# A change to a kernel

A Trainium2 kernel in raw Bass. Each change is traced through the code before it is run; then its result is given, and at the end why.

## The inputs

The reference program's inputs, by name, type and shape:

~~~text
L0_attn_a_x: float32 [8, 256, 128]
L0_attn_a_Mq: float32 [128, 512]
L0_attn_a_Mk: float32 [128, 512]
L0_attn_a_Mv: float32 [128, 128]
L0_attn_b_wq: float32 [128, 128]
L0_attn_b_w_down: float32 [128, 64]
L0_attn_b_wk_up: float32 [64, 128]
L0_attn_b_wv_up: float32 [64, 128]
L0_attn_b_wo: float32 [128, 128]
L0_ffn_w_gate: float32 [128, 8]
L0_ffn_b_gate: float32 [8]
L0_ffn_W1: float32 [8, 128, 512]
L0_ffn_b1: float32 [8, 512]
L0_ffn_W2: float32 [8, 512, 128]
L0_ffn_b2: float32 [8, 128]
~~~

## The kernel

This version passes the check below. Parts that the changes do not touch are left out, as marked.

~~~python
from contextlib import ExitStack
import numpy as np
import concourse.bass as bass
from concourse import mybir
ALU = mybir.AluOpType
ACT = mybir.ActivationFunctionType
AX = mybir.AxisListType
F32 = mybir.dt.float32
BF16 = mybir.dt.bfloat16
I32 = mybir.dt.int32
U32 = mybir.dt.uint32
P = 128
D = 128
B = 8
T = 256
NT = B * T // P
EPS = 1e-5
HA = 8
KA = 64
VA = D // HA
RT = T // HA
SCALE_A = 1.0 / 8.0
# ... lines 23 to 28 stand in the diff
HB = 16
DB = D // HB
LAT = 64
PAGE = 32
NPG = T // PAGE
SCALE_B = float(1.0 / np.sqrt(np.float32(DB)))
MASKED = -1e30
class Chain:
    def __init__(self, eng, sem):
        self.eng, self.sem, self.base, self.k = eng, sem, 0, 0
    def inc(self, ins):
        ins.then_inc(self.sem, 1)
        self.k += 1
    def wait(self):
        self.eng.wait_ge(self.sem, self.base + self.k)
# ... lines 44 to 48 left out
def build(nc, x_in, Mq_in, Mk_in, Mv_in, wq_in, wdown_in, wkup_in, wvup_in, wo_in,
          wg_in, bg_in, W1_in, b1_in, W2_in, b2_in, cst_in, sel_in, out, xs_dram):
    with ExitStack() as ctx:
        def sb(name, shape, dt=F32):
            return ctx.enter_context(nc.sbuf_tensor(name, shape, dt))
        def sem(name):
            return ctx.enter_context(nc.semaphore(name))
        x = sb("x", [P, NT, D])
        xnb = sb("xnb", [P, 2, 2, D])
        xnT = sb("xnT", [D, NT + 2, P])
# ... lines 59 to 63 left out
        ident = const("ident")
        stat = sb("stat", [P, 2, 2, 6])
        mv = sb("mv", [P, 2, 2, 2])
        rstd = sb("rstd", [P, 2, 2])
        consts = sb("consts", [P, 2, 2])
        Mq = sb("Mq", [D, HA * KA])
        Mk = sb("Mk", [D, HA * KA])
        Mv = sb("Mv", [D, HA * VA])
        xb = sb("xb", [D, 2, T])
        QT = sb("QT", [P, 2, HA, P])
        KT = sb("KT", [P, 2, 2, 4, HA, RT])
        Va = sb("Va", [P, 2, 2, HA * VA])
        E = sb("E", [P, 4, 2, 2, T])
        nmax = sb("nmax", [P, 4, 4])
        den = sb("den", [P, 4, 4])
# ... lines 79 to 87 stand in the diff
        zeros = sb("zeros", [P, D])
        lg = sb("lg", [P, 2, NE])
        lmax = sb("lmax", [P, 2])
        lsub = sb("lsub", [P, NT, NE])
        lexp = sb("lexp", [P, NT, NE])
        route_p = sb("route_p", [P, 2, NT])
        cand = sb("cand", [P, 2, NE])
        cmax = sb("cmax", [P, 2])
        onehot = sb("onehot", [P, 2, NE])
        pair = sb("pair", [P, NE])
        sofar = sb("sofar", [P, NE])
# ... lines 99 to 101 left out
        mine = sb("mine", [P, 2, NE])
        pos_f = sb("pos_f", [P, 2])
        pos = sb("pos", [P, NT], U32)
        posb = sb("posb", [P, 2, 2], U32)
        past = sb("past", [P, SLOTS, NE])
        expert_f = sb("expert_f", [P, SLOTS])
        expert = sb("expert", [P, SLOTS], I32)
        skip = sb("skip", [P, NE])
        skipped = sb("skipped", [P, SLOTS, NE])
        row_f = sb("row_f", [P, SLOTS])
# ... lines 112 to 118 stand in the diff
        sel = sb("sel", [P, HB, P], BF16)
        identb = sb("identb", [P, P], BF16)
        wq = sb("wq", [D, HB * DB])
        wdown = sb("wdown", [D, LAT])
        wkv = sb("wkv", [LAT, 2 * D])
        wo = sb("wo", [D, D])
        latT = sb("latT", [LAT, T])
        turn = sb("turn", [P, 2, 2, 2, D])
        rest = sb("rest", [P, 2, 2, D])
        rest2 = sb("rest2", [P, 2, 2, D])
# ... lines 129 to 143 left out
        kT = KT[:, :, :, :, :, :].rearrange("p a h s j i -> p (a h s j i)").bitcast(BF16).rearrange(
            "p (a n h t) -> p a n h t", a=2, h=2, t=T)
        Eb = E[:, :, :, :, :].rearrange("p s h c q -> p (s h c q)")[:, 0:2 * 3 * 512].rearrange(
            "p (a k c) -> p a k c", a=2, c=512)
        pb = [ctx.enter_context(nc.psum_tensor(f"bank{i}", [P, 512], F32)) for i in range(4)]
        S4 = ctx.enter_context(nc.psum_tensor("S4", [P, 4, 512], F32))
        S = [S4[:, 0:2, :], S4[:, 2:4, :]]
        loaded = sem("loaded")
        x_loaded = [sem(f"x_loaded{g}") for g in range(4)]
        stored = sem("stored")
# ... lines 154 to 160 stand in the diff
        a_evd = sem("a_evd")
        a_eva = sem("a_eva")
        a_scores = sem("a_scores")
        a_max = sem("a_max")
        a_exp = sem("a_exp")
        a_rden = sem("a_rden")
        a_vs = sem("a_vs")
        a_av = sem("a_av")
        a_ot = sem("a_ot")
        a_f = sem("a_f")
        a_x = sem("a_x")
# ... lines 172 to 180 stand in the diff
              ("const", "chain0", "zero", "xb", "p1", "latT", "turnq", "p2", "turnk", "v", "vb", "chain", "split", "rep", "tq", "qT", "tk",
               "kT", "kTa", "s", "max", "mchain", "ms", "mt", "mT", "st", "exp", "pv", "ot", "on", "rsum", "att",
               "at", "attT", "y", "x")}
        b_loaded = sem("b_loaded")
        sel_loaded = sem("sel_loaded")
        w_loaded = sem("w_loaded")
# ... lines 187 to 192 stand in the diff
            for u in range(2):
                mask = const(name)[:, 16 * u:16 * u + 16].unsqueeze(1).unsqueeze(1).to_broadcast([P, 2, HB, 16])
                copies.append((t[:, :, u, :, 48:64], mask))
        copies.append((identb[:, :], ident))
        def own(n, c):
            return n == 3 or (n == 1 and isinstance(c, int) and c >= B - 2)
        def normed(n, c, p):
            if own(n, c):
                return yg[:, 2 * c:2 * c + 2, :]
            return xnb[:, p, :, :]
        def waits(eng, s, value):
            if not isinstance(value, int) or value > 0:
                eng.wait_ge(s, value)
        def live(tile):
            return not isinstance(tile, int) or 0 <= tile < SLOTS
        def there(b):
            return not isinstance(b, int) or 0 <= b < B
        def b_rounds(eng, round_):
            for b in (-1, 0):
                round_(b, b % 2)
            with eng.Fori(0, 2) as h:
# ... lines 214 to 220 left out
        def b_parts(eng, chain, p, k):
# ... lines 222 to 226 left out
            if k == 0:
                flat = [turn[:, j, :, :, :].rearrange("p i u c -> p (i u c)") for j in range(2)]
                chain.inc(eng.tensor_tensor(rest[:, :, :, :].rearrange("p i u c -> p (i u c)"), flat[0], flat[1], ALU.add))
            for i in range(2):
                if k == 0:
                    chain.inc(eng.tensor_tensor(part(i, 0), view(turn[:, 0, :, :, :], i), view(turn[:, 1, :, :, :], i),
                                                ALU.add))
                elif k == 1:
                    chain.inc(eng.tensor_tensor(part(i, 1), view(rest, i), part(i, 0), ALU.subtract))
                    chain.inc(eng.tensor_tensor(view(rest2, i), view(rest, i), part(i, 0), ALU.subtract))
# ... lines 237 to 254 stand in the diff
        def _(sp):
            for g in range(4):
                sp.dma_start(x[:, 4 * g:4 * g + 4, :], x_view[:, 4 * g:4 * g + 4, :]).then_inc(x_loaded[g], 16)
            sp.dma_start(cst[:, :], cst_in).then_inc(loaded, 16)
            sp.dma_start(Mq[:, :], Mq_in).then_inc(loaded, 16)
            sp.dma_start(Mk[:, :], Mk_in).then_inc(loaded, 16)
            sp.dma_start(Mv[:, :], Mv_in).then_inc(loaded, 16)
            sp.dma_start(yg[:, :, :], sel_in.rearrange("p (h k) -> p h k", h=HB)).then_inc(sel_loaded, 16)
            sp.dma_start(wq[:, :], wq_in).then_inc(b_loaded, 16)
            sp.dma_start(wdown[:, :], wdown_in).then_inc(b_loaded, 16)
            sp.dma_start(wkv[:, 0:D], wkup_in).then_inc(b_loaded, 16)
            sp.dma_start(wkv[:, D:2 * D], wvup_in).then_inc(b_loaded, 16)
# ... lines 267 to 294 stand in the diff
                sp.wait_ge(ffn[1]["x"], 2 * c + 2)
                sp.dma_start(out_view[:, 2 * c:2 * c + 2, :], x[:, 2 * c:2 * c + 2, :]).then_inc(stored, 16)
            sp.wait_ge(stored, 16 * B)
        def evacuate_a(eng, p, i, bank):
            copy = eng.tensor_copy if eng.engine == mybir.EngineType.DVE else eng.copy
            j0 = 4 * bank
            if i == 0:
                src = pb[bank][:, :].rearrange("p (j t) -> p j t", j=4)
                if eng.engine == mybir.EngineType.DVE:
                    return eng.tensor_scalar(QT[:, p, j0:j0 + 4, :], src, SCALE_A, None, ALU.mult)
                return eng.mul(QT[:, p, j0:j0 + 4, :], src, SCALE_A)
# ... lines 306 to 309 left out
                        dst = KT[64 * h:64 * h + 64, p, h, :, j0 + jj:j0 + 4:2, :].rearrange("p s m i -> p m s i")
                        last = copy(dst, src[:, :, h, :].rearrange("p m (s i) -> p m s i", s=4))
                return last
            src = pb[bank][:, 0:HA * 32].rearrange("p (j c d) -> p j c d", j=HA, c=2)
            last = copy(Va[:, p, :, :].rearrange("p c (j d) -> p j c d", d=VA), src)
            return last
        @block.vector
        def _(dve):
            def norm_stats(n, c, p):
                s = norm[n]
# ... lines 320 to 326 stand in the diff
            def norm_apply(n, c, p):
                s = norm[n]
                dve.wait_ge(s["rstd"], c + 1)
                if own(n, c):
                    if n == 1:
                        dve.wait_ge(copied, len(copies))
                elif isinstance(c, int) and c < 2:
                    if n > 0:
                        dve.wait_ge(norm[n - 1]["xt"], B)
                        if n == 2:
                            dve.wait_ge(ffn[0][f"scat{p}"], 16 * (NT // 2 - 2))
                else:
                    dve.wait_ge(s["xt"], c - 1)
                    if n % 2:
                        dve.wait_ge(ffn[n // 2][f"scat{p}"], (c - p) * 16)
                for u in range(2):
                    last = dve.tensor_scalar(normed(n, c, p)[:, u, :], x[:, bass.ds(c * 2 + u, 1), :].squeeze(1),
                                             mv[:, p, u, 0:1], rstd[:, p, u:u + 1], ALU.subtract, ALU.mult)
                last.then_inc(s["xn"], 1)
            def route_logits(n, c, p, bank):
                f = ffn[n]
                chain = Chain(dve, f["chain1"])
                chain.restart(c * 7)
                dve.wait_ge(f["logits"], c + 1)
                chain.link(dve.tensor_tensor(lg[:, :, :], bank[:, 0:2 * NE].rearrange("p (t e) -> p t e", e=NE),
                                             bg[:, :].unsqueeze(1).to_broadcast([P, 2, NE]), ALU.add))
                chain.link(dve.tensor_reduce(lmax[:, :], lg[:, :, :], AX.X, ALU.max))
                lmb = lmax[:, :].unsqueeze(2).to_broadcast([P, 2, NE])
                chain.inc(dve.tensor_tensor(lsub[:, bass.ds(c * 2, 2), :], lg[:, :, :], lmb, ALU.subtract))
                chain.link(dve.tensor_tensor(cand[:, :, :], lg[:, :, :], lmb, ALU.is_equal))
                chain.link(dve.tensor_tensor(cand[:, :, :], cand[:, :, :],
                                             const("order").unsqueeze(1).to_broadcast([P, 2, NE]), ALU.mult))
                chain.link(dve.tensor_reduce(cmax[:, :], cand[:, :, :], AX.X, ALU.max))
                chain.link(dve.tensor_tensor(onehot[:, :, :], cand[:, :, :],
                                             cmax[:, :].unsqueeze(2).to_broadcast([P, 2, NE]), ALU.is_equal))
                assert chain.k == 7
                dve.tensor_tensor(pair[:, :], onehot[:, 0, :], onehot[:, 1, :], ALU.add).then_inc(f["counts"], 1)
            def route_places(n, c, p, bank):
                f = ffn[n]
                chain = Chain(dve, f["chain2"])
                chain.restart(c * 5)
                dve.wait_ge(f["rank"], c + 1)
                chain.link(dve.tensor_tensor(place[:, 0, :], bank[:, 2 * NE:3 * NE], const("region"), ALU.add))
                chain.link(dve.tensor_tensor(place[:, 1, :], place[:, 0, :], onehot[:, 0, :], ALU.add))
                chain.link(dve.tensor_tensor(mine[:, :, :], place[:, :, :], onehot[:, :, :], ALU.mult))
                chain.link(dve.tensor_reduce(pos_f[:, :], mine[:, :, :], AX.X, ALU.add))
                last = dve.tensor_copy(pos[:, bass.ds(c * 2, 2)], pos_f[:, :])
                if not own(2 * n + 1, c):
                    last = dve.tensor_copy(posb[:, p, :], pos_f[:, :])
                last.then_inc(f["pos"], 1)
                chain.link(dve.tensor_tensor(sofar[:, :], sofar[:, :], pair[:, :], ALU.add))
# ... lines 378 to 399 left out
            def a_step(b, hp, p, lag, nxt):
                g = b * 4 + hp
                dve.wait_ge(a_scores, g + 1)
                dve.tensor_reduce(nmax[:, hp, :], S4[:, 2 * (hp % 2):2 * (hp % 2) + 2, :]
# ... lines 404 to 432 left out
                dve.tensor_copy(OT[:, :, :, q, :], pb[2][:, 0:128].rearrange("p (h j i) -> p h j i", h=2, j=2)
                                ).then_inc(a_ot, 1)
            def a_add(b, bank=pb[3]):
                dve.wait_ge(a_f, b + 1)
                xs = x[:, bass.ds(b * 2, 2), :]
                dve.tensor_tensor(xs, xs, bank[:, 0:256].rearrange("p (h c) -> p h c", h=2), ALU.add
                                  ).then_inc(a_x, 1)
            dve.wait_ge(a_zero, 2)
            for i in range(3):
                a_evacuate(0, 0, i)
# ... lines 443 to 449 stand in the diff
                for hp in range(4):
                    a_step(h * 2 + 4, hp, 0, True, True)
            for hp in range(4):
                a_step(7, hp, 1, True, False)
            a_recip(31, 3)
            norm_apply(1, 6, 0)
            a_outT(30, 2)
            route_logits(0, 5, 1, pb[3])
            a_outT(31, 3)
            route_places(0, 5, 1, pb[3])
# ... lines 460 to 467 left out
            def ffn_table(n):
# ... lines 469 to 471 left out
                dve.wait_ge(f["totals"], 1)
                link(dve.tensor_tensor(above[:, :, :], pb[3][:, 3 * NE:4 * NE].unsqueeze(2).to_broadcast([P, NE, NT]),
                                       const("steps").unsqueeze(1).to_broadcast([P, NE, NT]), ALU.is_gt))
                link(dve.tensor_reduce(tiles[:, 0, :], above[:, :, :], AX.X, ALU.add))
                link(dve.tensor_tensor_scan(tiles[:, 1, :], const("ones")[:, 0:NE], tiles[:, 0, :], 0.0,
                                            ALU.mult, ALU.add))
                chain.inc(dve.tensor_tensor(past[:, :, :],
                                            const("slots").unsqueeze(2).to_broadcast([P, SLOTS, NE]),
                                            tiles[:, 1, :].unsqueeze(1).to_broadcast([P, SLOTS, NE]), ALU.is_ge))
                link(dve.tensor_scalar(skip[:, :], tiles[:, 0, :], -float(P), float(REGION), ALU.mult, ALU.add))
                chain.inc(dve.tensor_reduce(expert_f[:, :], past[:, :, :], AX.X, ALU.add))
                link(dve.tensor_tensor(skipped[:, :, 0:NE - 1], past[:, :, 0:NE - 1],
                                       skip[:, 0:NE - 1].unsqueeze(1).to_broadcast([P, SLOTS, NE - 1]), ALU.mult))
                chain.inc(dve.tensor_scalar(expert[:, :], expert_f[:, :], float(NE - 1), None, ALU.min))
                link(dve.tensor_reduce(row_f[:, :], skipped[:, :, 0:NE - 1], AX.X, ALU.add))
                dve.scalar_tensor_tensor(out=row[:, :], in0=const("slots"), scalar=float(P), in1=row_f[:, :],
                                         op0=ALU.mult, op1=ALU.add).then_inc(f["table"], 1)
            def ffn_weights(n):
                f = ffn[n]
                chain = Chain(dve, f["chain"])
                chain.restart(9)
                dve.wait_ge(f["exp"], 2)
                chain.link(dve.tensor_reduce(route_p[:, 1, :], lexp[:, :, :], AX.X, ALU.add))
                chain.link(dve.reciprocal(route_p[:, 0, :], route_p[:, 1, :]))
# ... lines 496 to 502 stand in the diff
                        dve.wait_ge(f["xt"], s + 2)
                        waits(dve, f["h"], s)
# ... lines 505 to 523 stand in the diff
                for t in (2 * c, 2 * c + 1):
                    dve.scalar_tensor_tensor(out=x[:, t, :], in0=yg[:, t, :], scalar=route_p[:, 0, t:t + 1],
                                             in1=x[:, t, :], op0=ALU.mult, op1=ALU.add).then_inc(f["x"], 1)
            dve.wait_ge(ffn[0]["chain1"], 7 * B)
            dve.sem_inc(ffn[0]["exp"], 1)
            ffn_table(0)
            ffn_weights(0)
            ffn_tiles(0)
            def b_turn(b, i, src, done):
                dve.wait_ge(bs["latT"] if i == 0 else bs["v"], b + 1)
                cos = const("cos").rearrange("p (u d) -> p u d", u=2)
                sin = const("sin").rearrange("p (u r) -> p u r", u=2)
                for u in range(2):
                    v = src(u).rearrange("p (h d) -> p h d", d=DB)
                    o = [turn[:, k, i, u, :].rearrange("p (h d) -> p h d", d=DB) for k in range(2)]
                    c = cos[:, u, :].unsqueeze(1).to_broadcast([P, HB, DB])
                    sn = sin[:, u, 0:DB].unsqueeze(1).to_broadcast([P, HB, DB])
# ... lines 541 to 548 left out
            def b_repeat(b, p):
                dve.wait_ge(bs["split"], b + 1)
                waits(dve, bs["tk"], b * 2 - 2)
                for t, hi, mid in ((qs, (0, 1), (2, 3)), (ks, (0, 2), (1, 3))):
                    v = t[:, p, :, :, :].rearrange("p u h c -> p (u h) c")
                    dst = v[:, :, 8 * hi[1]:8 * hi[1] + 32].rearrange("p n (m d) -> p n m d", d=8)[:, :, 0:4:3, :]
                    dve.tensor_copy(dst, v[:, :, 0:8].unsqueeze(2).to_broadcast([P, 2 * HB, 2, 8]))
                    last = dve.tensor_copy(v[:, :, 8 * mid[1]:8 * mid[1] + 8], v[:, :, 8 * mid[0]:8 * mid[0] + 8])
                last.then_inc(bs["rep"], 1)
            def b_max(b, q):
                if q == 0:
                    waits(dve, bs["ms"], b)
# ... lines 561 to 566 left out
                dve.tensor_reduce(nm[:, 0, 4 * q:4 * q + 4], S4[:, 3, :].rearrange("p (h k) -> p h k", h=4),
                                  AX.X, ALU.max, negate=True).then_inc(bs["max"], 1)
            def b_normal(b, u):
# ... lines 570 to 573 left out
                waits(dve, bs["at"], b)
                dve.tensor_tensor(att[:, u, :].rearrange("p (h d) -> p h d", d=DB), o[:, :, 0:DB],
                                  rsum[:, u, :].unsqueeze(2).to_broadcast([P, HB, DB]), ALU.mult
# ... lines 577 to 585 left out
            def b_round(b, p):
# ... lines 587 to 621 left out
                if l:
                    dve.wait_ge(bs["at"], b)
# ... lines 624 to 630 left out
                if l:
                    dve.wait_ge(bs["y"], b)
                    xs = x[:, bass.ds((b - 1) * 2, 2), :]
                    dve.tensor_tensor(xs, xs, pb[1][:, 0:T].rearrange("p (u c) -> p u c", u=2), ALU.add
# ... lines 635 to 661 left out
            dve.sem_inc(bs["split"], 1)
# ... lines 663 to 668 left out
            dve.wait_ge(ffn[1]["chain1"], 7 * B)
            dve.sem_inc(ffn[1]["exp"], 1)
# ... lines 671 to 676 left out
        def _(act):
            def norm_out(n, c, p, bank):
                s = norm[n]
                act.wait_ge(s["xt"], c + 1)
# ... lines 681 to 684 left out
                else:
                    dst = xnT[:, 2 * c:2 * c + 2, :]
                act.copy(dst, bank[:, 0:T].rearrange("p (t c) -> p t c", t=2)).then_inc(s["xnT"], 1)
# ... lines 688 to 692 left out
            def a_step(b, hp, p, lag, nxt):
# ... lines 694 to 698 left out
                for h in range(2):
                    for c in range(2):
                        k = 2 * h + c
                        last = act.activation(E[:, hp, h, c, :], S[hp % 2][:, h, c * T:(c + 1) * T], ACT.Exp,
                                              bias=nmax[:, hp, k:k + 1], accum_out=den[:, hp, k:k + 1])
# ... lines 704 to 721 left out
            with act.Fori(0, 2) as h:
                for hp in range(4):
                    a_step(h * 2 + 3, hp, 1, True, True)
                for hp in range(4):
                    a_step(h * 2 + 4, hp, 0, True, True)
            for hp in range(4):
                a_step(7, hp, 1, True, False)
            def ffn_exp(n):
                f = ffn[n]
                act.wait_ge(f["exp"], 1)
# ... lines 732 to 750 stand in the diff
            ffn_tiles(0)
            def b_latent(b):
                act.wait_ge(bs["p1"], b + 1)
                waits(act, bs["p2"], b)
                act.copy(latT[:, :], pb[0][0:LAT, T:2 * T]).then_inc(bs["latT"], 1)
            def b_v(b, p):
                act.wait_ge(bs["p2"], b + 1)
                src = pb[0][:, :].rearrange("p (u i h d) -> p u i h d", u=2, i=2, d=DB)
                waits(act, bs["vb"], b - 1)
                act.copy(vst[:, p, :, :].rearrange("p u (h d) -> p u h d", d=DB), src[:, :, 1, :, :]).then_inc(bs["v"], 1)
# ... lines 761 to 768 left out
            def b_exp(b, q):
                act.wait_ge(bs["st"], b * 4 + q + 1)
                waits(act, bs["pv"], b * 4 + q - 1)
                act.activation(Eb[:, q % 2, :, :], S4[:, 0:3, :], ACT.Exp, scale=SCALE_B).then_inc(bs["exp"], 1)
# ... lines 773 to 801 left out
            def b_router(b, point):
                h = router_at(b, point)
                if h is not None:
# ... lines 805 to 814 left out
        def _(pool):
            pool.memset(zeros[:, :], 0.0).then_inc(pool_const, 1)
            pool.memset(consts[:, 0, :], EPS).then_inc(pool_const, 1)
            pool.memset(consts[:, 1, :], -0.5).then_inc(pool_const, 1)
            pool.memset(sofar[:, :], 0.0).then_inc(pool_const, 1)
            pool.memset(xnT[:, NT:NT + 2, :], 0.0).then_inc(pool_const, 1)
            pool.wait_ge(pool_const, 5)
            def inverse_deviation(n, c, p):
                s = norm[n]
                pool.wait_ge(s["mv"], c + 1)
                pool.tensor_tensor(rstd[:, p, :], mv[:, p, :, 1], consts[:, 0, :], ALU.add).then_inc(s["vareps"], 1)
                pool.wait_ge(s["vareps"], c + 1)
                pool.tensor_tensor(rstd[:, p, :], rstd[:, p, :], consts[:, 1, :], ALU.pow).then_inc(s["rstd"], 1)
# ... lines 828 to 834 stand in the diff
                                            in_=normed(2 * n + 1, c, p)[:, u, :], in_offset=None).then_inc(f[f"scat{p}"], 16)
            for c in range(3):
                inverse_deviation(0, c, c % 2)
                if c == 1:
                    pool.memset(KT[:, 1, :, :, :, :], 0.0).then_inc(a_zero, 1)
            pool.memset(Vb[:, :, :, :, :], 0.0).then_inc(bs["const"], 1)
            pool.memset(ms[:, :, :], 0.0).then_inc(bs["const"], 1)
            pool.wait_ge(bs["const"], 2)
            pool.memset(Vb[:, :, :, :, DB:DB + 1], 1.0).then_inc(bs["const"], 1)
            def a_stage(b, p):
                pool.tensor_tensor(xb[:, p, :].rearrange("p (u t) -> p u t", u=2), xnT[:, bass.ds(b * 2, 2), :],
                                   zeros[:, :].unsqueeze(1).to_broadcast([P, 2, P]), ALU.add).then_inc(a_xb, 1)
            def a_values(g, q, p, reuse):
# ... lines 848 to 850 left out
                v = Va[:, p, :, :].unsqueeze(1).to_broadcast([P, 2, 2, HA * VA])
                r = rden[:, q, :].rearrange("p (h c) -> p h c", h=2).unsqueeze(3).to_broadcast([P, 2, 2, HA * VA])
                pool.tensor_tensor(vs[:, q, :, :, :], v, r, ALU.mult).then_inc(a_vs, 1)
            def a_batch(b, p, lag, ahead):
                for hp in range(4):
                    if hp == 0:
                        pool.wait_ge(a_evd, b * 3 + 3)
                    if hp == (3 if isinstance(b, int) and b < 3 else 0) and ahead:
                        pool.wait_ge(a_proj, b * 5 + 5)
                        if isinstance(b, int):
                            pool.wait_ge(norm[0]["xnT"], b + 3)
# ... lines 862 to 872 left out
            with pool.Fori(0, 2) as h:
# ... lines 874 to 882 left out
            pool.wait_ge(ffn[0]["totals"], 1)
            pool.memset(sofar[:, :], 0.0).then_inc(pool_const, 1)
            def gather(n, c):
                f = ffn[n]
                for t in (2 * c, 2 * c + 1):
                    pool.indirect_dma_start(out=yg[:, t, :], out_offset=None, in_=xs_dram,
                                            in_offset=bass.IndirectOffsetOnAxis(pos[:, t:t + 1], 0)
                                            ).then_inc(gathered[c], 16)
            def all_out(n):
                f = ffn[n]
                pool.wait_ge(f["out0"], 16 * ((SLOTS + 1) // 2))
                pool.wait_ge(f["out1"], 16 * (SLOTS // 2))
# ... lines 895 to 900 left out
            def b_stage(b, p):
                pool.tensor_tensor(xb[:, p, :].rearrange("p (u t) -> p u t", u=2), xnT[:, bass.ds(b * 2, 2), :],
                                   zeros[:, :].unsqueeze(1).to_broadcast([P, 2, P]), ALU.add).then_inc(bs["xb"], 1)
            def b_split(b, p):
# ... lines 905 to 910 left out
                waits(pool, bs["tk"], b * 2 - 2)
# ... lines 912 to 914 left out
                pool.sem_inc(bs["split"], 1)
            def b_maxima(b):
# ... lines 917 to 919 left out
                waits(pool, bs["mt"], b)
                parts = ms[:, :, 0:3 * HB].rearrange("p u (h k) -> p u h k", k=3)
                chain.link(pool.tensor_tensor(
                    parts[:, :, :, 0], nm[:, :, :], zeros[:, 0:2 * HB].rearrange("p (u h) -> p u h", u=2), ALU.add))
# ... lines 924 to 926 left out
                pool.sem_inc(bs["ms"], 1)
            def b_place_v(b, p):
                pool.wait_ge(bs["v"], b + 1)
                waits(pool, bs["pv"], b * 4 - 4)
                z = zeros[:, :].rearrange("p (h d) -> p h d", d=DB)
                for u in range(2):
                    last = pool.tensor_tensor(Vb[:, p, u, :, 0:DB], vst[:, p, u, :].rearrange("p (h d) -> p h d", d=DB), z,
                                              ALU.add)
# ... lines 935 to 963 left out
            pool.wait_ge(norm[2]["xnT"], B)
# ... lines 965 to 973 left out
        def _(pe):
            def norm_transpose(n, c, p, bank):
                s = norm[n]
                pe.wait_ge(s["xn"], c + 1)
                if n % 2 == 0 and not (n == 0 and c < 2):
                    waits(pe, s["xnT"], c - (0 if n == 0 else 1))
                for u in range(2):
                    last = pe.transpose(bank[:, u * P:(u + 1) * P], normed(n, c, p)[:, u, :], ident)
                last.then_inc(s["xt"], 1)
            def logits(n, c, p, bank):
                pe.wait_ge(norm[2 * n + 1]["xnT"], c + 1)
                for u in range(2):
                    last = pe.matmul(bank[:, u * NE:(u + 1) * NE], xnTb[:, p, u, :], wg[:, :], start=True, stop=True)
                last.then_inc(ffn[n]["logits"], 1)
            def ranks(n, c, bank):
                f = ffn[n]
                pe.wait_ge(f["counts"], c + 1)
                waits(pe, f["chain2"], c * 5)
                pe.matmul(bank[:, 2 * NE:3 * NE], const("ones"), sofar[:, :], start=True, stop=False)
                pe.matmul(bank[:, 2 * NE:3 * NE], const("before"), pair[:, :], start=False, stop=True
                          ).then_inc(f["rank"], 1)
            def totals(n):
                f = ffn[n]
                pe.wait_ge(f["chain2"], 5 * B)
                pe.matmul(pb[3][:, 3 * NE:4 * NE], const("ones"), sofar[:, :], start=True, stop=True
                          ).then_inc(f["totals"], 1)
# ... lines 1000 to 1002 left out
            def a_project(b, p, i, free):
                if i == 0:
                    if isinstance(b, int) and b < 2:
                        pe.wait_ge(norm[0]["xnT"], b + 1)
# ... lines 1007 to 1050 left out
            def a_step(b, hp, p, lag, nxt):
# ... lines 1052 to 1063 left out
                if hp == 0 and there(b - 3): logits(0, b - 3, 1 - p, pb[3])
# ... lines 1065 to 1070 left out
                if hp == 2 and lag:
                    if there(b - 3):
                        pe.wait_ge(ffn[0]["pos"], b - 2)
                    if isinstance(b, int) and b == 1:
                        pe.wait_ge(norm[0]["xnT"], B)
                    a_final(b - 1)
                if hp >= 2 or lag:
                    if not (hp == 2 and not lag):
                        pe.wait_ge(a_ot, g - 2)
                    a_values_out(g - 2, (hp + 2) % 4)
                if isinstance(b, int) and 4 * b + hp + 2 < B:
                    norm_transpose(0, 4 * b + hp + 2, hp % 2, pb[3])
            pe.wait_ge(pool_const, 5)
            for i in range(3):
                a_project(0, 0, i, i > 0)
# ... lines 1086 to 1092 stand in the diff
                for hp in range(4):
                    a_step(h * 2 + 4, hp, 0, True, True)
            for hp in range(4):
                a_step(7, hp, 1, True, False)
            pe.wait_ge(a_ot, 30)
            a_values_out(30, 2)
            logits(0, 5, 1, pb[3])
            norm_transpose(1, 6, 0, pb[1])
            pe.wait_ge(a_ot, 31)
            a_values_out(31, 3)
            ranks(0, 5, pb[3])
            a_final(7, pb[0])
            pe.wait_ge(ffn[0]["pos"], 6)
            logits(0, 6, 0, pb[3])
            ranks(0, 6, pb[3])
            pe.wait_ge(norm[1]["xnT"], 7)
            norm_transpose(1, 7, 1, pb[1])
            pe.wait_ge(ffn[0]["pos"], 7)
            logits(0, 7, 1, pb[3])
            ranks(0, 7, pb[3])
            totals(0)
# ... lines 1114 to 1123 stand in the diff
                        if isinstance(s, int):
                            pe.wait_ge(f[f"in{1 - par}"], 16 * ((s + 1) // 2 + 1))
                        else:
                            pe.wait_ge(f[f"in{1 - par}"], (s + 1 - (1 - par)) * 8 + 16)
# ... lines 1128 to 1153 stand in the diff
                    pe.wait_ge(norm[2]["xnT"], b + 1)
                else:
                    pe.wait_ge(bs["xb"], b - 1)
                for u in range(2):
                    pe.matmul(pb[0][:, u * D:(u + 1) * D], xb[:, p, u * P:(u + 1) * P], wq[:, :], start=True, stop=True)
                pe.matmul(pb[0][0:LAT, T:2 * T], wdown[:, :], xb[:, p, :], start=True, stop=True).then_inc(bs["p1"], 1)
            def b_kv(b):
                pe.wait_ge(bs["latT"], b + 1)
                pe.wait_ge(bs["turnq"], b + 1)
                for u in range(2):
# ... lines 1164 to 1181 left out
            def b_scores(b, p, q):
# ... lines 1183 to 1185 left out
                before = (b * 4 + q) * 3 - 2
                for d in range(2):
                    n = 2 * q + d
                    waits(pe, bs["max"], before + d)
                    pe.matmul(pb[2 + d][:, :], qT[:, p, n, P:T], kT[:, p, n, :, :], start=True, stop=True
                              ).then_inc(bs["s"], 1)
                waits(pe, bs["max"], before + 2)
                for d in range(2):
                    n = 2 * q + d
                    last = pe.matmul(S4[:, 3, d * T:(d + 1) * T], qT[:, p, n, 0:P], kT[:, p, n, :, 0:P],
# ... lines 1196 to 1200 left out
            def b_scoresT(b, p, q):
                if q == 0:
                    pe.wait_ge(bs["mT"], b + 1)
                waits(pe, bs["exp"], b * 4 + q)
                for d in range(2):
                    for h in range(2):
                        n, hh = 2 * q + d, 4 * q + 2 * d + h
                        dst = S4[:, d, h * T:(h + 1) * T]
                        pe.matmul(dst, kT[:, p, n, h, 0:P], qT[:, p, n, :], start=True, stop=False)
                        pe.matmul(dst, sel[:, hh, :], mT[:, :, :], start=False, stop=True)
                        dst = S4[:, 2, (2 * d + h) * P:(2 * d + h + 1) * P]
# ... lines 1212 to 1214 left out
            def b_values(b, p, q):
                if q == 0:
                    pe.wait_ge(bs["vb"], b + 1)
                pe.wait_ge(bs["exp"], b * 4 + q + 1)
# ... lines 1219 to 1225 left out
            def b_natural(b, p, u):
                if u == 0:
                    pe.wait_ge(bs["ot"], b * 4 + 4)
                for q in range(4):
                    last = pe.transpose(pb[1][:, q * P:(q + 1) * P], OTb[:, p, q, u * P:(u + 1) * P], ident)
                last.then_inc(bs["on"], 1)
            def b_round(b, p):
# ... lines 1233 to 1241 left out
                if l:
                    waits(pe, bs["x"], b - 1)
# ... lines 1244 to 1252 left out
                if n and router_at(b, 0) is not None:
                    pe.wait_ge(norm[3]["xnT"], router_at(b, 0))
                    waits(pe, ffn[1]["pos"], router_at(b, 0) - 1)
# ... lines 1256 to 1260 left out
                if c:
                    waits(pe, bs["att"], b * 2 - 1)
# ... lines 1263 to 1277 left out
                if l:
                    pe.wait_ge(bs["att"], b * 2)
                    if c: pe.wait_ge(bs["ot"], b * 4 + 2)
                    for u in range(2):
                        last = pe.transpose(pb[1][:, u * P:(u + 1) * P], att[:, u, :], ident)
                    last.then_inc(bs["at"], 1)
# ... lines 1284 to 1306 left out
            def router_first(h):
# ... lines 1308 to 1313 left out
                if there(h - 2):
                    waits(pe, ffn[1]["pos"], h - 2)
                    logits(1, h - 2, h % 2, pb[3])
                if there(h - 1):
                    waits(pe, norm[3]["xnT"], h - 1)
# ... lines 1319 to 1343 left out
            totals(1)
            ffn_tiles(1)
def _constants():
    i = np.arange(P)
    cols = {}
    cols["ident"] = np.eye(P)
# ... lines 1350 to 1364 left out
    cols["slots"] = np.tile(np.arange(SLOTS), (P, 1))
    cols["ones"] = np.ones((P, P))
    cols["before"] = np.triu(np.ones((P, P)), 1)
# ... lines 1368 to 1380 left out
def kernel(**inputs):
# ... lines 1382 to 1390 left out
    xs = nc.dram_tensor("slots", (ROWS, D), F32).ap()
# ... lines 1392 to 1394 left out
~~~

## The check

Each version is built for the chip and then run in the instruction-level simulator with its race detector on. The run must end, and the outputs must be finite and agree with the reference within bounds. A version can fail by a data race, a semaphore race, a deadlock, NaN or inf, wrong values, a read of memory that it has not written, or a refusal by the build. The simulator fills memory that was never written with NaN and refuses most reads of bytes that still belong to an earlier tile.

## Change 1, to the kernel above

~~~diff
--- before.py
+++ after.py
@@ -23,6 +23,7 @@
 NE = 8
 MLP = 512
 MC = MLP // P
+NW = 3
 SLOTS = NT + NE - 1
 REGION = NT * P
 ROWS = NE * REGION + (SLOTS - NT) * P
@@ -79,9 +80,9 @@
         rden = sb("rden", [P, 4, 4])
         vs = sb("vs", [P, 4, 2, 2, HA * VA])
         OT = sb("OT", [P, 2, 2, 4, RT])
-        W1 = sb("W1", [D, NE, MLP])
+        W1 = sb("W1", [D, NW, MLP])
         W2 = sb("W2", [P, NE, MC, D])
-        b1 = sb("b1", [P, NE, MLP])
+        b1 = sb("b1", [P, NE, MC])
         b2 = sb("b2", [P, NE, D])
         wg = sb("wg", [D, NE])
         bg = sb("bg", [P, NE])
@@ -112,7 +113,6 @@
         row = sb("row", [P, SLOTS], I32)
         xg = sb("xg", [P, 2, D])
         xgT = sb("xgT", [D, 2, P])
-        hb = sb("hb", [P, 2, MLP])
         hT = sb("hT", [P, 2, MC, P])
         yo = sb("yo", [P, 2, D])
         yg = sb("yg", [P, NT, D])
@@ -154,7 +154,7 @@
         norm = []
         for n in range(4):
             norm.append({k: sem(f"n{n}_{k}") for k in
-                         ("stats", "go", "mv", "vareps", "rstd", "xn", "xt", "xnT")})
+                         ("stats", "mv", "vareps", "rstd", "xn", "xt", "xnT")})
         a_zero = sem("a_zero")
         a_xb = sem("a_xb")
         a_proj = sem("a_proj")
@@ -172,9 +172,9 @@
         ffn = []
         for n in range(2):
             ffn.append({k: sem(f"f{n}_{k}") for k in
-                        ("logits", "chain", "chain1", "chain2", "exp", "counts", "rank", "totals", "pos", "go",
+                        ("logits", "chain", "chain1", "chain2", "exp", "counts", "rank", "totals", "pos",
                          "table", "scat0", "scat1",
-                         "in0", "in1", "xt", "xgT", "h", "hb", "ht", "hT", "y", "yo",
+                         "in0", "in1", "w0", "w1", "w2", "xt", "xgT", "h", "hTa", "hTd", "y", "yo",
                          "out0", "out1", "x")})
         gathered = [sem(f"gathered{c}") for c in range(B)]
         bs = {k: sem(f"b_{k}") for k in
@@ -187,6 +187,8 @@
         pool_const = sem("pool_const")
         copied = sem("copied")
         slots_zero = sem("slots_zero")
+        dve_go = sem("dve_go")
+        pool_go = sem("pool_go")
         block = ctx.enter_context(nc.Block())
         copies = [(sel[:, 4 * k:4 * k + 4, :], yg[:, 4 * k:4 * k + 4, :]) for k in range(4)]
         for t, name in ((qs, "qmask"), (ks, "kmask")):
@@ -237,18 +239,20 @@
                 else:
                     chain.inc(eng.tensor_tensor(part(i, 2), view(rest2, i), part(i, 1), ALU.subtract))
             chain.wait()
-        def slot_steps(eng, step, last):
+        def hidden(par, c):
+            return S4[:, 2 * par + c // 2, (c % 2) * P:(c % 2 + 1) * P]
+        def slot_steps(eng, step, last, first=-1):
             held = None
-            for s in range(-1, 3):
-                held = step(s, s % 2, held)
+            for s in range(first, 3):
+                held = step(s, s % 6, s // NW, held)
             each = 6
             with eng.Fori(0, (SLOTS - 5) // each) as k:
                 held = None
                 for i in range(each):
-                    held = step(k * each + (3 + i), (3 + i) % 2, held)
+                    held = step(k * each + (3 + i), (3 + i) % 6, k * (each // NW) + (3 + i) // NW, held)
             held = None
             for s in range(SLOTS - 2, last + 1):
-                held = step(s, s % 2, held)
+                held = step(s, s % 6, s // NW, held)
         x_view = x_in.rearrange("b (u p) d -> p (b u) d", p=P)
         out_view = out.rearrange("b (u p) d -> p (b u) d", p=P)
         @block.sync
@@ -267,28 +271,30 @@
             sp.dma_start(wo[:, :], wo_in).then_inc(b_loaded, 16)
             sp.dma_start(wg[:, :], wg_in).then_inc(w_loaded, 16)
             sp.dma_start(bg[:, :], bg_in.unsqueeze(0).to_broadcast([P, NE])).then_inc(w_loaded, 16)
-            sp.dma_start(W1[:, :, :], W1_in.rearrange("e d m -> d e m")).then_inc(w_loaded, 16)
             sp.dma_start(W2[:, :, :, :], W2_in.rearrange("e (c p) d -> p e c d", p=P)).then_inc(w_loaded, 16)
-            sp.dma_start(b1[:, :, :], b1_in.unsqueeze(0).to_broadcast([P, NE, MLP])).then_inc(w_loaded, 16)
+            sp.dma_start(b1[:, :, :].rearrange("p e c -> p (e c)"), b1_in.rearrange("e (c p) -> p (e c)", p=P), allow_slow_non_contiguous=True).then_inc(w_loaded, 16)
             sp.dma_start(b2[:, :, :], b2_in.unsqueeze(0).to_broadcast([P, NE, D])).then_inc(w_loaded, 16)
             sp.wait_ge(pool_const, 1)
             sp.dma_start(xs_dram.rearrange("(s p) d -> p s d", p=P),
                          zeros[:, :].unsqueeze(1).to_broadcast([P, ROWS // P, D])).then_inc(slots_zero, 16)
             def ffn_loads(n):
                 f = ffn[n]
+                sp.wait_ge(f["table"], 1)
+                def weights(s, m):
+                    e = sp.value_load(expert[0:1, bass.ds(s, 1)], min_val=0, max_val=NE - 1)
+                    waits(sp, f["h"], s - (NW - 1))
+                    sp.dma_start(W1[:, m % NW, :], W1_in[bass.ds(e, 1), :, :].squeeze(0)).then_inc(f[f"w{m % NW}"], 16)
+                def step(s, m, w, held):
+                    at = sp.value_load(row[0:1, bass.ds(s, 1)], min_val=0, max_val=ROWS - P)
+                    waits(sp, f["xt"], s - 1)
+                    sp.dma_start(xg[:, m % 2, :], xs_dram[bass.ds(at, P), :]).then_inc(f[f"in{m % 2}"], 16)
+                    if live(s + 2):
+                        weights(s + 2, m + 2)
+                weights(0, 0)
+                weights(1, 1)
                 sp.wait_ge(f["scat0"], 16 * NT // 2)
                 sp.wait_ge(f["scat1"], 16 * NT // 2)
-                sp.wait_ge(f["table"], 1)
-                def load(s, par):
-                    at = sp.value_load(row[0:1, bass.ds(s, 1)], min_val=0, max_val=ROWS - P)
-                    waits(sp, f["xt"], s - 1)
-                    sp.dma_start(xg[:, par, :], xs_dram[bass.ds(at, P), :]).then_inc(f[f"in{par}"], 16)
-                load(0, 0)
-                load(1, 1)
-                with sp.Fori(1, SLOTS // 2) as k:
-                    load(k * 2, 0)
-                    load(k * 2 + 1, 1)
-                load(SLOTS - 1, 0)
+                slot_steps(sp, step, SLOTS - 1, 0)
             ffn_loads(0)
             ffn_loads(1)
             for c in range(B):
@@ -320,7 +326,7 @@
                 for u in range(2):
                     dve.bn_stats(stat[:, p, u, :], x[:, bass.ds(c * 2 + u, 1), :].squeeze(1)).then_inc(s["stats"], 1)
                 dve.wait_ge(s["stats"], c * 2 + 2)
-                dve.sem_inc(s["go"], 1)
+                dve.sem_inc(dve_go, 1)
                 for u in range(2):
                     last = dve.bn_aggr(mv[:, p, u, :], stat[:, p, u, :])
                 last.then_inc(s["mv"], 1)
@@ -443,7 +449,7 @@
             for b in range(3):
                 for hp in range(4):
                     a_step(b, hp, b % 2, b > 0, True)
-            dve.wait_ge(w_loaded, 96)
+            dve.wait_ge(w_loaded, 80)
             with dve.Fori(0, 2) as h:
                 for hp in range(4):
                     a_step(h * 2 + 3, hp, 1, True, True)
@@ -496,7 +502,11 @@
             def ffn_tiles(n):
                 f = ffn[n]
                 dve.wait_ge(f["table"], 1)
-                def step(s, par, held):
+                def step(s, m, w, held):
+                    par, before = m % 2, held
+                    e = None
+                    if live(s - 1) and before is None:
+                        before = dve.value_load(expert[0:1, bass.ds(s - 1, 1)], min_val=0, max_val=NE - 1)
                     if live(s):
                         e = dve.value_load(expert[0:1, bass.ds(s, 1)], min_val=0, max_val=NE - 1)
                     if live(s + 1):
@@ -505,19 +515,21 @@
                         dve.tensor_copy(xgT[:, 1 - par, :], pb[0][:, 0:P]).then_inc(f["xgT"], 1)
                     if live(s):
                         dve.wait_ge(f["h"], s + 1)
-                        waits(dve, f["ht"], s - 1)
-                        dve.tensor_tensor(hb[:, par, :], S4[:, par, :], b1[:, bass.ds(e, 1), :].squeeze(1), ALU.add
-                                          ).then_inc(f["hb"], 1)
-                    if live(s - 2):
-                        e2 = dve.value_load(expert[0:1, bass.ds(s - 2, 1)], min_val=0, max_val=NE - 1)
-                        dve.wait_ge(f["y"], s - 1)
+                        waits(dve, f["y"], s - 1)
+                        for c in range(MC // 2, MC):
+                            last = dve.tensor_scalar(hT[:, par, c, :], hidden(par, c),
+                                                     b1[:, bass.ds(e, 1), c:c + 1].squeeze(1), 0.0, ALU.add, ALU.max)
+                        last.then_inc(f["hTd"], 1)
+                    if live(s - 1):
+                        dve.wait_ge(f["y"], s)
                         if isinstance(s, int):
-                            waits(dve, f[f"out{par}"], 16 * ((s - 2) // 2))
+                            waits(dve, f[f"out{1 - par}"], 16 * ((s - 1) // 2))
                         else:
-                            dve.wait_ge(f[f"out{par}"], (s - 2 - par) * 8)
-                        dve.tensor_tensor(yo[:, par, :], pb[1 + par][:, 0:D], b2[:, bass.ds(e2, 1), :].squeeze(1),
+                            dve.wait_ge(f[f"out{1 - par}"], (s - 1 - (1 - par)) * 8)
+                        dve.tensor_tensor(yo[:, 1 - par, :], pb[2 - par][:, 0:D], b2[:, bass.ds(before, 1), :].squeeze(1),
                                           ALU.add).then_inc(f["yo"], 1)
-                slot_steps(dve, step, SLOTS + 1)
+                    return e
+                slot_steps(dve, step, SLOTS)
             def ffn_add(n, c):
                 f = ffn[n]
                 dve.wait_ge(gathered[c], 32 * n + 32)
@@ -732,19 +744,23 @@
                 act.activation(lexp[:, :, :], lsub[:, :, :], ACT.Exp).then_inc(f["exp"], 1)
             def ffn_tiles(n):
                 f = ffn[n]
-                def step(s, par, held):
-                    if live(s - 3):
-                        at = act.value_load(row[0:1, bass.ds(s - 3, 1)], min_val=0, max_val=ROWS - P)
-                    if live(s - 1):
-                        act.wait_ge(f["ht"], s)
-                        waits(act, f["y"], s - 2)
-                        act.activation(hT[:, 1 - par, :, :], S4[:, 3 - par, :].rearrange("p (c t) -> p c t", c=MC),
-                                       ACT.Relu).then_inc(f["hT"], 1)
-                    if live(s - 3):
-                        act.wait_ge(f["yo"], s - 2)
-                        act.dma_start(xs_dram[bass.ds(at, P), :], yo[:, 1 - par, :]
-                                      ).then_inc(f[f"out{1 - par}"], 16)
-                slot_steps(act, step, SLOTS + 2)
+                def step(s, m, w, held):
+                    par = m % 2
+                    if live(s):
+                        e = act.value_load(expert[0:1, bass.ds(s, 1)], min_val=0, max_val=NE - 1)
+                    if live(s - 2):
+                        at = act.value_load(row[0:1, bass.ds(s - 2, 1)], min_val=0, max_val=ROWS - P)
+                    if live(s):
+                        act.wait_ge(f["h"], s + 1)
+                        waits(act, f["y"], s - 1)
+                        for c in range(MC // 2):
+                            last = act.activation(hT[:, par, c, :], hidden(par, c), ACT.Relu,
+                                                  bias=b1[:, bass.ds(e, 1), c:c + 1].squeeze(1))
+                        last.then_inc(f["hTa"], 1)
+                    if live(s - 2):
+                        act.wait_ge(f["yo"], s - 1)
+                        act.dma_start(xs_dram[bass.ds(at, P), :], yo[:, par, :]).then_inc(f[f"out{par}"], 16)
+                slot_steps(act, step, SLOTS + 1)
             norm_out(1, 6, 0, pb[1])
             norm_out(1, 7, 1, pb[1])
             ffn_exp(0)
@@ -828,7 +844,7 @@
             def scatter(n, c, p):
                 f = ffn[n]
                 pool.wait_ge(f["pos"], c + 1)
-                pool.sem_inc(f["go"], 1)
+                pool.sem_inc(pool_go, 1)
                 for u in range(2):
                     place = pos[:, 2 * c + u:2 * c + u + 1] if own(2 * n + 1, c) else posb[:, p, u:u + 1]
                     pool.indirect_dma_start(out=xs_dram, out_offset=bass.IndirectOffsetOnAxis(place, 0),
@@ -1086,7 +1102,7 @@
             for b in range(3):
                 for hp in range(4):
                     a_step(b, hp, b % 2, b > 0, True)
-            pe.wait_ge(w_loaded, 96)
+            pe.wait_ge(w_loaded, 80)
             with pe.Fori(0, 2) as h:
                 for hp in range(4):
                     a_step(h * 2 + 3, hp, 1, True, True)
@@ -1114,10 +1130,11 @@
             def ffn_tiles(n):
                 f = ffn[n]
                 pe.wait_ge(f["table"], 1)
-                def step(s, par, held):
-                    e, before, e2 = None, *(held or (None, None))
-                    if live(s - 2) and e2 is None:
-                        e2 = pe.value_load(expert[0:1, bass.ds(s - 2, 1)], min_val=0, max_val=NE - 1)
+                def step(s, m, w, held):
+                    par, before = m % 2, held
+                    e = None
+                    if live(s - 1) and before is None:
+                        before = pe.value_load(expert[0:1, bass.ds(s - 1, 1)], min_val=0, max_val=NE - 1)
                     if live(s):
                         e = pe.value_load(expert[0:1, bass.ds(s, 1)], min_val=0, max_val=NE - 1)
                     if live(s + 1):
@@ -1128,26 +1145,24 @@
                         waits(pe, f["xgT"], s + 1)
                         pe.transpose(pb[0][:, 0:P], xg[:, 1 - par, :], ident).then_inc(f["xt"], 1)
                     if live(s):
+                        pe.wait_ge(f[f"w{m % NW}"], w * 16 + 16)
                         pe.wait_ge(f["xgT"], s + 1)
-                        waits(pe, f["hb"], s - 1)
-                        pe.matmul(S4[:, par, :], xgT[:, par, :], W1[:, bass.ds(e, 1), :].squeeze(1), start=True, stop=True
-                                  ).then_inc(f["h"], 1)
+                        waits(pe, f["hTa"], s - 1)
+                        waits(pe, f["hTd"], s - 1)
+                        for c in range(MC):
+                            last = pe.matmul(hidden(par, c), W1[:, m % NW, c * P:(c + 1) * P], xgT[:, par, :],
+                                             start=True, stop=True)
+                        last.then_inc(f["h"], 1)
                     if live(s - 1):
-                        pe.wait_ge(f["hb"], s)
-                        waits(pe, f["hT"], s - 2)
+                        pe.wait_ge(f["hTa"], s)
+                        pe.wait_ge(f["hTd"], s)
+                        waits(pe, f["yo"], s - 2)
                         for c in range(MC):
-                            last = pe.transpose(S4[:, 3 - par, c * P:(c + 1) * P],
-                                                hb[:, 1 - par, c * P:(c + 1) * P], ident)
-                        last.then_inc(f["ht"], 1)
-                    if live(s - 2):
-                        pe.wait_ge(f["hT"], s - 1)
-                        waits(pe, f["yo"], s - 3)
-                        for c in range(MC):
-                            last = pe.matmul(pb[1 + par][:, 0:D], hT[:, par, c, :],
-                                             W2[:, bass.ds(e2, 1), c, :].squeeze(1), start=(c == 0), stop=(c == MC - 1))
+                            last = pe.matmul(pb[2 - par][:, 0:D], hT[:, 1 - par, c, :],
+                                             W2[:, bass.ds(before, 1), c, :].squeeze(1), start=(c == 0), stop=(c == MC - 1))
                         last.then_inc(f["y"], 1)
-                    return e, before
-                slot_steps(pe, step, SLOTS + 1)
+                    return e
+                slot_steps(pe, step, SLOTS)
             ffn_tiles(0)
             def b_q(b, p):
                 if isinstance(b, int) and b < 2:
~~~

### Trace

1. Hunks in order.
- Constants: `NW = 3`.
- SBUF: `W1` shrinks to three expert slots, `b1` becomes `[P, NE, MC]`, `hb` goes.
- Semaphores: both `go` entries become `dve_go` and `pool_go`; `hb`, `ht`, `hT` go; `w0`-`w2`, `hTa`, `hTd` come.
- `hidden` maps PSUM S4; `slot_steps` passes `m`, `w` and takes `first`.
- SP: no bulk W1 load, b1 transposed, expert weights streamed per slot.
- `w_loaded` 96 becomes 80 on DVE and PE.
- DVE, ACT and PE `ffn_tiles` rewritten: the hidden layer is produced transposed, with bias and relu split between ACT and DVE.

2. Space and counts. W1 drops from 16 KiB to 6 KiB per partition, b1 from 16 KiB to 128 bytes, and hb's 4 KiB goes. Semaphores: minus 4 and minus 8, plus 10 and plus 2, net zero. SP's remaining `w_loaded` loads are wg, bg, W2, b1, b2: 5 × 16 = 80, which matches both edited waits.

3. Do the slot indices hold? SLOTS = 16 + 8 − 1 = 23. The loop makes (23 − 5)//6 = 3 trips, covering slots 3 to 20, and the tail begins at 21. Middle trip k=1, i=2: s=11, m=5, w=2+1=3, and 11//3=3. At s=20: m=2, w=6, so PE waits for `w2` at 112; slots 2, 5, ..., 20 are seven loads, 112. At s=22: m=4, w=7, so `w1` at 128; slots 1, ..., 22 are eight loads. Counts agree.

4. Can a weight load overwrite live weights? `waits(sp, f["h"], s - (NW - 1))`: slot 3 waits for h ≥ 1, which is slot 0's matmul, the previous user of `W1[:, 0]`. Slot 22 waits for h ≥ 20, which covers slot 19. The same wait keeps two loads from sharing one in-flight semaphore.

5. Does SP deadlock? In step 2 SP issues `xg` for slot 2 (xt ≥ 1) before `weights(4, 4)` waits for h ≥ 2. PE step 1 transposes slot 2, whose load is issued, then multiplies slot 1, whose weights were requested earlier. Progress is possible; in the loop the h wait is s, satisfied by PE step s−1. The tail has no weights to request.

6. PSUM banks. Even slots use S4 banks 0 and 1, odd slots 2 and 3. ACT takes c=0,1 from bank 2·par, DVE takes c=2,3 from bank 2·par+1. They never share a bank. PE rewrites a parity after `hTa` and `hTd` reach s−1, meaning slot s−2 was read by both. The Trainium skill's page on PSUM says `first_mm` clears bits and not data over the bank; two single-matmul outputs in one bank therefore keep their values.

7. Second matmul. Slot s−1 goes to `pb[2 - par]`; PE waits for yo ≥ s−2, so slot s−3 has left that bank. `hT` is rewritten after y ≥ s−1, so slot s−2 was consumed. DVE writes `yo[:, 1 - par]` after the store of slot s−3: at s=23, `16 * 11` on `out0`, and slots 0, ..., 20 are eleven stores. ACT's last step, 24, stores slot 22 from parity 0. These orders hold.

8. Arithmetic. The b1 view puts `b1_in[e, c*128+p]` at `[p, e, c]`. `W1[:, m % NW, block c]` as stationary with `xgT` moving gives hidden units on partitions, tokens on the free axis, so a per-partition bias is right. ACT does Relu with bias; DVE does add then max 0. Values match the old path. Whether a register-held offset is accepted for a `[P, 1]` scalar operand the Trainium skill does not say; nothing printed refuses it.

9. Who orders each new reader of `expert`? DVE's last table instruction signals `f["table"]` after `expert` was written. PE has `pe.wait_ge(f["table"], 1)`, DVE has `dve.wait_ge(f["table"], 1)`, and SP gained `sp.wait_ge(f["table"], 1)` ahead of `weights(0, 0)`. ACT newly executes `e = act.value_load(expert[0:1, bass.ds(s, 1)], ...)`. Its `ffn_tiles` runs from `f = ffn[n]` straight to `def step` and then `slot_steps`; no table wait stands there.

10. Does something earlier on ACT cover it? Immediately before come `norm_out(1, 6, ...)`, `norm_out(1, 7, ...)` and `ffn_exp(0)`, whose wait is `act.wait_ge(f["exp"], 1)`. DVE produces that with `dve.sem_inc(ffn[0]["exp"], 1)`, which stands before `ffn_table(0)`. So `exp` = 1 says nothing about `expert`, which is written inside `ffn_table` after the `totals` wait and several chained operations.

11. ACT's first trips by hand. s=−1: slots −1 and −3 are not live, so nothing is done. s=0: `live(0)` is true, and the value load comes first; `act.wait_ge(f["h"], s + 1)` follows it. That later wait would imply the table through PE, but it is behind the read. In the old body the first ACT register load was `row` at s=3, after the waits for `ht` at s=1 and s=2; those carried the order through PE. The removed `ht` waits therefore carried ACT's only ordering with the table.

12. Consequence. DVE's write `chain.inc(dve.tensor_scalar(expert[:, :], ...))` and ACT's read of `expert[0, 0]` are unordered. ACT only has one small Exp activation between, while DVE must finish a chain of reductions and a scan, so the read is also likely to see unwritten bytes for n=0. For n=1, `exp` is again incremented after `chain1` alone; the table call there is left out, but the first occurrence suffices.

13. Remaining places. ACT reads `b1` only after h, which follows PE's `w_loaded` wait of 80. The `go` semaphores have no printed waiter, so merging them changes no printed order.

14. Weighing. Slot counts, banks, biases and handshakes hold. The fault is ACT's `value_load` of `expert` for slot 0 ahead of any wait that follows the table write. The conflict exists on every schedule and should be reported as a data race; a stale, out-of-range index from unwritten memory is a second possible form of the same fault. The forecast is failure by a data race on `expert`.

Verdict before the run: it fails with a data race (chance of passing: 6 in 100).

### Result

The version read memory that it had not written, or went out of bounds.

~~~text
RuntimeError: Attempt to read data for sbuf tensor expert (id: 54) accessed memory that's uninitialized
~~~

## Trying a fix

Steps 9 to 12 found this. The message names `expert`, uninitialized: ACT's `value_load` at s=0 reads it with only `f["exp"]` behind it. ACT has to wait for `f["table"]` before its first step, as DVE, PE and SP do; one wait covers both values of n.

~~~diff
--- before.py
+++ after.py
@@ -745,4 +745,5 @@
             def ffn_tiles(n):
                 f = ffn[n]
+                act.wait_ge(f["table"], 1)
                 def step(s, m, w, held):
                     par = m % 2
~~~

DVE raises `f["table"]` with its write of `row`, whose input `row_f` is reduced after `expert` is written, so the wait orders both tables before ACT's reads. No deadlock follows, since `ffn_exp` stands before the wait and `ffn_table` needs nothing from `ffn_tiles`. The remaining risk is a fault hidden behind this one, such as a register-held `[P, 1]` bias or an unordered reuse of `W1`; the slot counts recounted so far agree, which favours a pass. Chance of passing: 86 in 100.

The patched version passed the check.

The run confirms that `act.wait_ge(f["table"], 1)` cures the refused read; the patched version was not run on a chip. The left-out body of `link` is likely a wait that counts the write of `expert` too, before `table` rises. Nothing of the change is given up: ACT's first hidden activation waits for `h` anyway. Loading `e` after `act.wait_ge(f["h"], s + 1)` would likely serve too.

## Why change 1 failed

The deciding rule comes from the Trainium skill's architecture overview: the engines are independent processors, ordered only by semaphores.

In the kernel before the change ACT did not read `expert`. Its first table read, `row` at s=3, came after `act.wait_ge(f["ht"], s)` at s=1 and s=2, which PE could meet only past its own `table` wait.

A chip would be harmed too (not run): ACT could take stale bytes as the index that picks the bias.

The trace in hindsight. Steps 9 to 12 reached the cause; step 14 named the wrong form. It says the conflict "should be reported as a data race" and ranks unwritten memory as "a second possible form". That assumed the race detector reports before the read itself is refused.

Step 12 had already noted that the read is "likely to see unwritten bytes for n=0". Nothing printed writes `expert` before `ffn_table(0)`, ACT's read comes early, and the check refuses a read of unwritten memory at the read. A conflicting pair would need the write, which comes later.

Step 9 also errs in saying SP "gained" `sp.wait_ge(f["table"], 1)`; the wait was there and moved ahead of the `scat0` and `scat1` waits. That does not alter the finding. The patched version's pass bears out the counts and handshakes that step 14 says hold, as far as this check reaches.

To carry over. When a rewrite adds a register load on an engine or removes that engine's earlier waits, check that a wait before the first trip's load follows the table's write. If the read likely comes before the buffer's first write, forecast an unwritten read ahead of a data race.
